# A change to a kernel

A Trainium2 kernel in raw Bass. Each change is traced through the code before it is run; then its result is given, and at the end why.

## The inputs

From the reference program:

~~~python
kernel_name = 'mk_gnn_resnorm_d4_gnn_r32_c1c59d'
~~~

The reference program's inputs, by name, type and shape:

~~~text
x: float32 [3125, 64]
src: int32 [53125]
dst: int32 [53125]
edge_weight: float32 [53125]
edge_weight1: float32 [53125, 1]
node_vec1: float32 [3125, 1]
L0_gnn_W1: float32 [64, 64]
L0_gnn_b1: float32 [64]
L0_gnn_W2: float32 [64, 64]
L0_gnn_b2: float32 [64]
L1_gnn_eW1: float32 [129, 128]
L1_gnn_eb1: float32 [128]
L1_gnn_eW2: float32 [128, 128]
L1_gnn_eb2: float32 [128]
L1_gnn_nW1: float32 [192, 128]
L1_gnn_nb1: float32 [128]
L1_gnn_nW2: float32 [128, 64]
L1_gnn_nb2: float32 [64]
L2_gnn_W1: float32 [64, 1]
L2_gnn_W2: float32 [64, 1]
L2_gnn_W3: float32 [64, 64]
L2_gnn_W4: float32 [64, 192]
L3_gnn_W: float32 [11, 64, 64]
L3_gnn_bias: float32 [64]
~~~

## The kernel

This version passes the check below. Parts that the changes do not touch are left out, as marked.

~~~python
import math
import numpy as np
import concourse.bass as bass
from concourse import mybir
from contextlib import ExitStack, contextmanager
F32, BF16, I32 = mybir.dt.float32, mybir.dt.bfloat16, mybir.dt.int32
ALU = mybir.AluOpType
ACT = mybir.ActivationFunctionType
X = mybir.AxisListType.X
P = 128
V, E, D, H = 3125, 53125, 64, 128
NB = 25
B = V // NB
CH = E // B
W = 18
# ... lines 16 to 20 left out
KMAX = 10
REC = 8
DUP = 4
WP = 7
STEP = 96
DIAG = 108
ST = 20
# ... lines 28 to 35 left out
        self.eng, self.sem, self.base, self.n = eng, sem, 0, 0
# ... lines 37 to 40 left out
    def wait(self):
        self.eng.wait_ge(self.sem, self.base + self.n)
def in_pairs(eng, count, body, last=0):
# ... lines 44 to 52 left out
def place_edges(nc, a, c, t):
    with ExitStack() as s:
        sb = lambda n, sh, d: s.enter_context(nc.sbuf_tensor(n, sh, d))
        sem = lambda n: s.enter_context(nc.semaphore(n))
# ... lines 57 to 167 left out
        d1, keyed, totals, chained, ranked, hit_ready, hit_used, slotted, placed_in, counted2, cast, cut = map(sem, (
            "place_step", "keyed", "totals", "chained", "ranked", "hit_ready", "hit_used", "slotted", "placed_in",
            "placed_sum", "weights_cast", "weights_cut"))
        SET = 5
        wins = ((0, 13), (13, NB))
        with nc.Block() as block:
            @block.vector
            def _(dve):
# ... lines 176 to 193 left out
                for g in range(0, NB, SET):
                    some, half = slice(g * W, (g + SET) * W), slice(g * W // 2, (g + SET) * W // 2)
# ... lines 196 to 268 left out
            def _(pe):
# ... lines 270 to 277 left out
                for b in range(NB):
# ... lines 279 to 281 left out
                    mine = oh[:, b * W:(b + 1) * W, :]
# ... lines 283 to 329 left out
        HOT = 11
# ... lines 331 to 338 left out
        with nc.Block() as block:
# ... lines 340 to 381 left out
            def _(act):
# ... lines 383 to 387 left out
                def body(b, k):
                    act.wait_ge(stage_set, b + 1)
                    act.wait_ge(act_ready, b)
                    for j in range(HOT, W):
                        last = nc.scalar.activation(away[:, j - HOT, :], c.iota1_bf[:], ACT.Abs,
                                                    bias=stage[:, k, j - HOT:j - HOT + 1], scale=-1.0)
# ... lines 394 to 401 left out
def edge_tables(nc, c, t, slots):
    with ExitStack() as s:
        sb = lambda n, sh, d: s.enter_context(nc.sbuf_tensor(n, sh, d))
        sem = lambda n: s.enter_context(nc.semaphore(n))
# ... lines 406 to 415 left out
        with nc.Block() as block:
# ... lines 417 to 440 left out
            def _(pe):
                for bank, (lo, hi) in enumerate(held):
                    for i in range(lo, hi):
                        f, j = divmod(i, 5)
                        if f == 0:
                            pe.wait_ge(packed, 2)
                            some = t.dense[:, 5 * j:5 * j + 5, :].rearrange("p c t -> p (c t)")
                        elif i < NB:
                            pe.wait_ge(tabbed, f)
                            some = tab[:, f - 1, 5 * j:5 * j + 5, :].rearrange("p c b -> p (c b)")
                        else:
                            pe.wait_ge(overs, 1)
                            some = over[:]
# ... lines 454 to 466 left out
def l0_inputs(nc, ctx, t):
    sb = lambda n, sh, d: ctx.enter_context(nc.sbuf_tensor(f"L0_{n}", sh, d))
    sem = lambda n: ctx.enter_context(nc.semaphore(f"L0_{n}"))
    l = Bag()
    l.W1, l.W2, l.b1, l.b2 = sb("W1", [B, D], F32), sb("W2", [P, D], F32), sb("b1", [D, 1], F32), sb("b2", [B, D], F32)
    l.groups = [range(g, min(g + 6, NB)) for g in range(0, NB, 6)]
    xa = t.xa[:].rearrange("p b d -> p (b d)")
# ... lines 474 to 477 left out
def load_xT(sp, a, l, g):
    lo, hi = l.groups[g][0] * B, (l.groups[g][-1] + 1) * B
    sp.dma_start(l.xT[g % 2][0:D, 0:hi - lo], a["xT"][:, lo:hi]).then_inc(l.xT_in[g % 2], 16)
def l1_weights(nc, ctx):
    sb = lambda n, sh, d: ctx.enter_context(nc.sbuf_tensor(f"L1_{n}", sh, d))
# ... lines 483 to 487 left out
    w.w_in = ctx.enter_context(nc.semaphore("L1_weights_in"))
# ... lines 489 to 499 left out
def count_matrices(nc, a, c, t, m2_d, rows_d, l0):
    with ExitStack() as s:
        sb = lambda n, sh, d: s.enter_context(nc.sbuf_tensor(n, sh, d))
        sem = lambda n: s.enter_context(nc.semaphore(n))
        pb = lambda n: s.enter_context(nc.psum_tensor(n, [P, 512], F32))
        NG, NU, EV, MV = len(GROUPS), 3, 7, 6
# ... lines 506 to 519 left out
        src1 = t.src1[:].rearrange("p (c b) -> p c b", b=NB)
        dst1 = t.dst1[:].rearrange("p (c b) -> p c b", b=NB)
        wparts = t.wparts[:].rearrange("p k (c b) -> p k c b", b=NB)
        with nc.Block() as block:
# ... lines 524 to 534 left out
            def _(dve):
# ... lines 536 to 550 left out
                def one_hots(k, g):
                    n, u = 2 * len(GROUPS[g]), min(g // 2, NU - 1)
                    lo = 8 * g - 16 * u
# ... lines 554 to 637 left out
            def _(sp):
# ... lines 639 to 644 left out
                def send_rows(u, m):
                    some, cut = slice(u * NB + m, (u + 1) * NB, 4), STEP * m % P
# ... lines 647 to 670 left out
        last = nc.tensor.matmul(ps[:, 0:3 * D], mat[0:B, kb, ob * B:ob * B + P],
                                parts[:, kb].rearrange("p r d -> p (r d)"), start=(kb == 0), stop=(kb == NB - 1))
    return last
def split(nc, S, parts, src, rest):
    S(nc.vector.tensor_copy(parts(0), src))
    S.wait()
    S(nc.vector.tensor_tensor(rest, src, parts(0), ALU.subtract))
    S.wait()
    S(nc.vector.tensor_copy(parts(1), rest))
    S.wait()
    return nc.vector.tensor_tensor(parts(2), rest, parts(1), ALU.subtract)
# ... lines 682 to 684 left out
def normalize(nc, dve, S, y, stats, mv, std, rstd, out, var_ready, std_ready, counted=0, known=0, chunks=1,
              chunk_done=None):
    S.wait()
    for b in range(counted, NB):
        S(nc.vector.bn_stats(stats[:, b, :], y[:, b, :]))
    S.wait()
    for b in range(known, NB):
        last = nc.vector.bn_aggr(mv[:, b, :], stats[:, b, :])
    last.then_inc(var_ready, 1)
    dve.wait_ge(var_ready, 1)
    S(nc.vector.tensor_tensor(y[:], y[:], mv[:, :, 0:1].broadcast_to([B, NB, D]), ALU.subtract))
    dve.wait_ge(std_ready, 1)
    S(nc.vector.reciprocal(rstd[:], std[:]))
    S.wait()
    for blocks in halves(chunks):
        last = nc.vector.tensor_tensor(out[:, blocks], y[:, blocks], rstd[:, blocks].unsqueeze(2).broadcast_to(
            [B, blocks.stop - blocks.start, D]), ALU.mult)
        if chunk_done:
            last.then_inc(chunk_done, 1)
    return last
def roots(nc, act, c, mv, std, var_ready, std_ready):
    act.wait_ge(var_ready, 1)
    nc.scalar.activation(std[:], mv[:, :, 1], ACT.Sqrt, bias=c.eps[0:B, :]).then_inc(std_ready, 1)
def norm_buffers(sb):
    return (sb("bn", [B, NB, 6], F32), sb("mean_var", [B, NB, 2], F32), sb("std", [B, NB], F32),
            sb("rstd", [B, NB], F32))
# ... lines 711 to 713 left out
def gcn_layers(nc, a, c, t, l0, l1):
    with ExitStack() as s:
        sb = lambda n, sh, d: s.enter_context(nc.sbuf_tensor(f"L0_{n}", sh, d))
        sem = lambda n: s.enter_context(nc.semaphore(f"L0_{n}"))
        pb = lambda n: s.enter_context(nc.psum_tensor(f"L0_{n}", [P, 512], F32))
        parts = [sb(f"gparts{i}", [B, NB, 3, D], BF16) for i in range(2)]
        xT, W1, W2, b1, b2, groups = l0.xT, l0.W1, l0.W2, l0.b1, l0.b2, l0.groups
        small_in, x_in, xT_in = l0.small_in, l0.x_in, l0.xT_in
        rest = sb("rest", [B, 6, D], F32)
        sumr = [sb(f"sumr{i}", [B, D], F32) for i in range(2)]
        hT = [sb(f"hT{i}", [P, B], F32) for i in range(2)]
        bn, mv, std, rstd = norm_buffers(sb)
        psT, psZ = ([pb(f"{n}{i}") for i in range(2)] for n in ("psT", "psZ"))
# ... lines 727 to 729 left out
        zeroed, h_ready, parts_ready, sums, summed, turned, relued, z_ready, step, xb, y2, var, root = map(
            sem, ("zeroed", "h_ready", "parts_ready", "sums_ready", "sum_kept",
                  "turned", "hidden_ready", "z_ready", "gcn_step", "x_bias", "rows_done", "var_ready", "std_ready"))
        y = t.xa
        chunks = [slice(lo, hi) for lo, hi in ((0, 8), (8, 16), (16, 23), (23, NB))]
        with nc.Block() as block:
# ... lines 736 to 831 left out
            def _(dve):
# ... lines 833 to 863 left out
                ends = [blocks.stop - 1 for blocks in chunks]
                def take_stats(b):
                    S(nc.vector.bn_stats(bn[:, b, :], y[:, b, :]))
                    S.wait()
                    last = nc.vector.bn_aggr(mv[:, b, :], bn[:, b, :])
                    if b in ends:
                        last.then_inc(var, 1)
                    else:
                        S(last)
                def scale_rows(i):
                    blocks = chunks[i]
                    some = [B, blocks.stop - blocks.start, D]
# ... lines 876 to 901 left out
def edge_network(nc, a, c, t, rows_d, m2_d, w, l2):
    HOT, DENSE = NC * P, ST * P
    EG = [list(range(g, g + 4)) for g in range(0, ST, 4)]
    def windows_of(g):
        for cc in range(NB):
            lo, hi = max(STEP * cc, 4 * P * g), min(STEP * cc + P, 4 * P * (g + 1), (ST - 1) * P)
# ... lines 908 to 911 left out
    with ExitStack() as s:
        sb = lambda n, sh, d: s.enter_context(nc.sbuf_tensor(f"L1_{n}", sh, d))
        sem = lambda n: s.enter_context(nc.semaphore(f"L1_{n}"))
        pb = lambda n: s.enter_context(nc.psum_tensor(f"L1_{n}", [P, 512], F32))
# ... lines 916 to 923 left out
        eb1, nb1, nb2, wd, eb2, w_in = w.eb1, w.nb1, w.nb2, w.wd, w.eb2, w.w_in
# ... lines 925 to 942 left out
        bn, mv, std, rstd = kept_norm_buffers(t)
        ps_pre, ps_z2, ps_agg = ([pb(f"{n}{i}") for i in range(2)] for n in ("ps_pre", "ps_z2", "ps_agg"))
        ps_n, ps_p = pb("ps_n"), pb("ps_p")
        zeroed, mix_clear, turned, x1t_ready, q_ps, q_cast, q_cut, q_done, prep, wd_set, q_tail = map(sem, (
# ... lines 947 to 956 left out
        NG = len(EG)
# ... lines 958 to 1047 left out
        with nc.Block() as block:
# ... lines 1049 to 1072 left out
            def _(pe):
# ... lines 1074 to 1076 left out
                def layer1(b, k, g):
                    bank, lo, hi = (k * NG + g) % 2, 4 * P * g, 4 * P * (g + 1)
# ... lines 1079 to 1152 left out
            def _(act):
                def stage_x(b, k):
                    nc.scalar.copy(xs[k][:], x1T[:, bass.ds(b * B, B)]).then_inc(xs_ready, 1)
# ... lines 1156 to 1169 left out
                def mid_part(b, k, g):
                    act.wait_ge(cut, done(b, g))
                    nc.scalar.copy(e2_parts[buf(k, g)][:, 1, :], e2[buf(k, g)][:]).then_inc(mid_done, 1)
                def keep_agg(b, k):
                    act.wait_ge(seg_done, NG * b + NG)
                    act.wait_ge(n1_ready, b + 1)
                    nc.scalar.copy(aggs[k][:], ps_agg[k][:, 0:B]).then_inc(agg_ready, 1)
                def node_silu(b, k):
# ... lines 1178 to 1180 left out
                    nc.scalar.activation(z1[:], ps_n[:, 0:B], ACT.Silu, bias=nb1[:]).then_inc(z1_ready, 1)
# ... lines 1182 to 1207 left out
            def _(dve):
                S = Steps(dve, step)
                def split_p(b, k):
# ... lines 1211 to 1214 left out
                    dve.wait_ge(step, 3 * b)
                    v = nc.vector
                    v.tensor_copy(pp[k][:, 0, :], ps_p[0:B, 0:H]).then_inc(step, 1)
                    dve.wait_ge(step, 3 * b + 1)
                    v.tensor_tensor(rest[0:B, 0:H], ps_p[0:B, 0:H], pp[k][:, 0, :], ALU.subtract).then_inc(step, 1)
                    dve.wait_ge(step, 3 * b + 2)
                    v.tensor_copy(pp[k][:, 1, :], rest[0:B, 0:H]).then_inc(step, 1)
                    dve.wait_ge(step, 3 * b + 3)
                    v.tensor_tensor(pp[k][:, 2, :], rest[0:B, 0:H], pp[k][:, 1, :], ALU.subtract).then_inc(p_ready, 1)
                def take_stats(b):
                    dve.wait_ge(out_kept, b + 2)
                    row = lambda x: x[:, bass.ds(b, 1), :].rearrange("p o d -> p (o d)")
                    nc.vector.bn_stats(row(bn), row(t.xa)).then_inc(stats, 1)
# ... lines 1228 to 1233 left out
                def rows_to_hot(b, k):
                    if not first(b):
                        dve.wait_ge(hot_ready, NG * (b - 1) + 1)
                    nc.vector.tensor_copy(
                        codes[k][:], t.dense[:, bass.ds(b, 1), :].rearrange("p o t -> p (o t)").unsqueeze(2)
                        .broadcast_to([P, ST, DUP])).then_inc(staged, 1)
# ... lines 1240 to 1245 left out
                def add_bias(b, k, g):
# ... lines 1247 to 1250 left out
                    nc.vector.tensor_tensor(
                        e2[buf(k, g)][:].rearrange("p (i h) -> p i h", h=H),
                        ps_z2[bank][:].rearrange("p (i h) -> p i h", h=H),
                        eb2[:].unsqueeze(1).broadcast_to([P, len(tiles), H]), ALU.add).then_inc(biased, 1)
                def cut_high(b, k, g):
                    e = e2[buf(k, g)][:]
                    dve.wait_ge(silu2_done, done(b, g))
                    nc.vector.tensor_tensor(e, e, e2_parts[buf(k, g)][:, 0, :], ALU.subtract).then_inc(cut, 1)
                def cut_mid(b, k, g):
                    part = e2_parts[buf(k, g)]
                    dve.wait_ge(mid_done, done(b, g))
                    nc.vector.tensor_tensor(part[:, 2, :], e2[buf(k, g)][:], part[:, 1, :], ALU.subtract
                                            ).then_inc(split_done, 1)
# ... lines 1264 to 1301 left out
                for g in (NG - 2, NG - 1):
                    cut_high(z, 0, g)
# ... lines 1304 to 1306 left out
                    cut_mid(z, 0, g)
                dve.wait_ge(stats, NB - 1)
                for b in range(NB - 1):
                    nc.vector.bn_aggr(mv[:, b, :], bn[:, b, :])
                keep_out(NB - 1, 0)
                take_stats(NB - 1)
                dve.wait_ge(stats, NB)
                nc.vector.bn_aggr(mv[:, NB - 1, :], bn[:, NB - 1, :])
def l2_weights(nc, ctx):
    sb = lambda n, sh, d: ctx.enter_context(nc.sbuf_tensor(f"L2_{n}", sh, d))
# ... lines 1317 to 1320 left out
    w.w_in, w.tail_in = (ctx.enter_context(nc.semaphore(n)) for n in ("L2_weights_in", "L2_tail_in"))
    return w
def load_l2_weights(sp, a, w):
    n = "L2_gnn_"
    for out_, in_ in ((w.W3T[0:D], a["W3T"]), (w.W4a[:], a["W4T"][0:D]), (w.W4b[:], a["W4T"][D:2 * D]),
                      (w.mix[0:D, 0:D], a["W4T"][2 * D:3 * D]), (w.w1c[:], a[n + "W1"]), (w.w2c[:], a[n + "W2"]),
                      (w.mix[D:D + 2, D:2 * D], a[n + "W1"].rearrange("d o -> (d o)").partition_broadcast(2))):
        sp.dma_start(out_, in_).then_inc(w.w_in, 16)
def message_layer(nc, a, c, t, m2_d, l2):
    with ExitStack() as s:
        sb = lambda n, sh, d: s.enter_context(nc.sbuf_tensor(f"L2_{n}", sh, d))
        sem = lambda n: s.enter_context(nc.semaphore(f"L2_{n}"))
        pb = lambda n: s.enter_context(nc.psum_tensor(f"L2_{n}", [P, 512], F32))
        parts = sb("parts", [B, NB, 3, D], BF16)
        base = sb("base", [B, NB, D], F32)
        x2T = [sb(f"x2T{i}", [P, 4 * B], F32) for i in range(2)]
        feat = sb("feat", [P, V], F32)
# ... lines 1338 to 1354 stand in the diff
            @block.sync
            def _(sp):
                sp.wait_ge(feat_clear, 1)
                sp.dma_start(feat[D:D + 2, :], a["node_vec1"].partition_broadcast(2)).then_inc(nv_in, 16)
                for i in range(HEAD + 3, NB):
                    for to, of in spans(t.mat[:, i, :], m2_d[i]):
                        sp.dma_start(to, of).then_inc(l2.tail_in, 16)
            @block.gpsimd
            def _(pool):
                nc.gpsimd.memset(feat[D:P], 0.0).then_inc(feat_clear, 1)
                for i in range(2):
                    nc.gpsimd.memset(x2T[i][D:P], 0.0).then_inc(zeroed, 1)
            @block.scalar
            def _(act):
                nc.scalar.activation(std[:], mv[:, :, 1], ACT.Sqrt, bias=c.eps[0:B, :]).then_inc(x2_root, 1)
                def keep_columns(g):
                    n = len(groups[g])
                    act.wait_ge(turned, g + 1)
                    if g >= 2:
                        act.wait_ge(hmu_ps, g - 1)
                    nc.scalar.copy(x2T[g % 2][0:D, 0:n * B].rearrange("p (b n) -> p b n", n=B),
                                   psT[g % 2][0:D, 0:n * P].rearrange("p (b n) -> p b n", n=P)[:, :, 0:B]
                                   ).then_inc(x2t, 1)
                def node_values(g):
                    nv = feat[D:D + 2, cols(g)]
                    nc.scalar.activation(nv, nv, ACT.Relu, scale=c.sign[D:D + 2, :]).then_inc(nv_set, 1)
                keep_columns(0)
                keep_columns(1)
                for g, blocks in enumerate(groups):
                    if 1 < g + 1 < len(groups):
                        keep_columns(g + 1)
                    act.wait_ge(hmu_ps, g + 1)
                    nc.scalar.activation(feat[0:D, cols(g)], psM[g % 2][0:D, 0:len(blocks) * B], ACT.Relu
                                         ).then_inc(hmut, 1)
                    if g == 0:
                        act.wait_ge(nv_in, 16)
# ... lines 1391 to 1397 stand in the diff
                    pe.wait_ge(x2_set, g + 1)
                    if g >= 2:
                        pe.wait_ge(x2t, g - 1)
                    for i, b in enumerate(groups[g]):
                        last = nc.tensor.transpose(psT[g % 2][0:D, i * P:i * P + B], t.xb[:, b, :], c.ident[0:B, 0:B])
                    last.then_inc(turned, 1)
# ... lines 1404 to 1411 left out
                def hidden(g):
                    n = len(groups[g])
# ... lines 1414 to 1418 left out
                pe.wait_ge(zeroed, 2)
                hidden(0)
                pe.wait_ge(g_set, 1)
                for g, blocks in enumerate(groups):
                    k, n = g % 2, len(blocks)
                    if g + 2 < len(groups):
                        turn(g + 2)
                    if g + 1 < len(groups):
                        hidden(g + 1)
                    if g >= 2:
                        pe.wait_ge(parts_ready, g - 1)
# ... lines 1430 to 1437 left out
                pe.wait_ge(parts_ready, len(groups))
                for b in range(NB):
                    if b >= 2:
                        pe.wait_ge(kept, b - 1)
                    spread(pe, nc, t.mat, b, parts, psT[b % 2]).then_inc(sums, 1)
            @block.vector
            def _(dve):
                S = Steps(dve, step)
                v = nc.vector
                def scale_rows(g):
                    blocks = slice(groups[g][0], groups[g][-1] + 1)
                    some = [B, len(groups[g]), D]
                    S(v.tensor_tensor(t.xa[:, blocks], t.xa[:, blocks], mv[:, blocks, 0:1].broadcast_to(some),
                                      ALU.subtract))
                    if g == 0:
                        dve.wait_ge(x2_root, 1)
                        S(v.reciprocal(rstd[:], std[:]))
                    S.wait()
                    v.tensor_tensor(t.xb[:, blocks], t.xa[:, blocks], rstd[:, blocks].unsqueeze(2).broadcast_to(some),
# ... lines 1457 to 1466 left out
                for g in range(2, len(groups)):
                    scale_rows(g)
                S(v.reduce_sum(we[:], t.wsum[:, :, 0:6].rearrange("p b (s r) -> p b s r", r=3), X))
# ... lines 1470 to 1473 left out
                v.tensor_copy(mix[D:D + 2, 0:D], psG[D:D + 2, 128:128 + D]).then_inc(g_set, 1)
                for g, blocks in enumerate(groups):
                    n, b = len(blocks), blocks[0]
                    dve.wait_ge(z_ps, g + 1)
                    S(v.tensor_copy(base[:, b:b + n, :], z_of(g)[:, :, D:2 * D]))
                    if g:
# ... lines 1480 to 1485 stand in the diff
                    dve.wait_ge(sums, b + 1)
                    if b >= 1:
                        dve.wait_ge(kept, b)
                    S(v.reduce_sum(r, psT[b % 2][0:B, 0:3 * D].rearrange("p (r d) -> p d r", r=3), X))
                    S.wait()
                    for i in range(2):
                        S(v.scalar_tensor_tensor(r, ge[:, i, :], we[:, b, i:i + 1], r, ALU.mult, ALU.add))
                        S.wait()
                    S(v.scalar_tensor_tensor(r, r, 0.0, base[:, b, :], ALU.max, ALU.add))
# ... lines 1495 to 1505 stand in the diff
        sem = lambda n: s.enter_context(nc.semaphore(f"L3_{n}"))
        pb = lambda n: s.enter_context(nc.psum_tensor(f"L3_{n}", [P, 512], F32))
# ... lines 1508 to 1516 stand in the diff
        rest = [spare[:, D:2 * D], spare[:, 2 * D:3 * D]]
# ... lines 1518 to 1536 stand in the diff
        with nc.Block() as block:
            @block.sync
            def _(sp):
                sp.dma_start(Wk[0:D], a["L3_gnn_W"].rearrange("k i o -> i k o")).then_inc(w_in, 16)
                sp.dma_start(bias[:], a["L3_gnn_bias"].partition_broadcast(B)).then_inc(w_in, 16)
                rows = out.rearrange("(b p) d -> p b d", p=B)
                for i, blocks in enumerate(chunks):
                    sp.wait_ge(written, i + 1)
                    sp.dma_start(rows[:, blocks], t.xb[:, blocks]).then_inc(stored, 16)
                sp.wait_ge(stored, 16 * len(chunks))
            @block.gpsimd
            def _(pool):
                nc.gpsimd.memset(Wk[D:P], 0.0).then_inc(zeroed, 1)
                nc.gpsimd.memset(x3T[D:P], 0.0).then_inc(zeroed, 1)
# ... lines 1551 to 1578 stand in the diff
                    stage(KMAX - 4 - it)
                for i, blocks in enumerate(chunks):
                    act.wait_ge(var, i + 1)
                    nc.scalar.activation(std[:, blocks], mv[:, blocks, 1], ACT.Sqrt, bias=c.eps[0:B, :]
                                         ).then_inc(root, 1)
            @block.tensor
            def _(pe):
                def turn(g):
                    if g >= 2:
                        pe.wait_ge(x3t, g - 1)
# ... lines 1589 to 1611 stand in the diff
                    for b in [NB - 1] + list(range(NB - 1)):
                        last = nc.tensor.matmul(product_of(b), x3T[:, b * B:(b + 1) * B], wk[:], start=True,
                                                stop=True)
                        if b in (NB - 1, NB - 2):
                            last.then_inc(xw_ready, 1)
                def term(it, src):
                    for b in range(NB):
                        ps = psA[(NB * src + b) % 2]
                        pe.wait_ge(bank_free, NB * it + b + 1)
                        if b == 0 and src == 0:
                            pe.wait_ge(last_kept, it + 2)
                        for kb in range(NB):
                            if b == 0:
                                pe.wait_ge(parts_ready, NB * it + kb + 1)
                            last = nc.tensor.matmul(ps[:, 0:3 * D], t.mat[0:B, kb, b * B:b * B + P],
                                                    parts[src][:, kb].rearrange("p r d -> p (r d)"),
                                                    start=(kb == 0), stop=(kb == NB - 1))
                        last.then_inc(sums, 1)
                for it in range(0, KMAX, 2):
                    products(it)
                    term(it, 0)
                    term(it + 1, 1)
            @block.vector
            def _(dve):
                S = Steps(dve, step)
# ... lines 1637 to 1663 stand in the diff
                def less(b, src):
                    half = slice((1 - src) * D, (2 - src) * D)
                    v.tensor_tensor(diff[b % 2][:], (product_of(b) if b < NB - 1 else x_last)[:, half], y[:, b, :],
                                    ALU.subtract).then_inc(xw_used, 1)
                def term(it, src):
                    S.base, S.n = start + NB * PER * it, 0
                    if src == 0:
                        dve.wait_ge(xw_ready, it + 1)
                        for i in range(2):
                            v.tensor_copy(x_last[:, i * D:(i + 1) * D], product_of(NB - 1)[:, i * D:(i + 1) * D]
                                          ).then_inc(last_kept, 1)
                        dve.wait_ge(xw_ready, it + 2)
                        dve.wait_ge(last_kept, it + 2)
                    less(0, src)
                    for b in range(NB):
                        k = b % 2
                        ps, r, d, e = psA[(NB * src + b) % 2], sumr[k][:], diff[k][:], rest[k][:]
                        p = lambda i: parts[1 - src][:, b, i, :]
                        u, mine = y[:, b, :], some[:, b:b + 1]
                        dve.wait_ge(sums, NB * it + b + 2)
                        dve.wait_ge(parts_ready, NB * it + NB + b)
                        v.reduce_sum(r, ps[0:B, 0:3 * D].rearrange("p (r d) -> p d r", r=3), X).then_inc(bank_free, 1)
                        if b + 1 < NB:
                            less(b + 1, src)
                        dve.wait_ge(bank_free, NB * it + b + 3)
                        dve.wait_ge(xw_used, NB * it + b + 2)
                        S(v.scalar_tensor_tensor(u, r, scale2[:, b:b + 1], d, ALU.mult, ALU.add))
                        S.wait()
                        S(v.tensor_scalar(p(0), u, mine, None, ALU.mult))
                        S.wait()
                        S(v.scalar_tensor_tensor(e, u, mine, p(0), ALU.mult, ALU.subtract))
# ... lines 1695 to 1697 left out
                        v.tensor_tensor(p(2), e, p(1), ALU.subtract).then_inc(parts_ready, 1)
                    assert S.n == NB * PER
                def scale_rows(i):
                    blocks = chunks[i]
                    n = blocks.stop - blocks.start
                    dve.wait_ge(var, i + 1)
                    S(v.tensor_tensor(y[:, blocks], y[:, blocks], mv[:, blocks, 0:1].broadcast_to([B, n, D]),
                                      ALU.subtract))
                    dve.wait_ge(root, i + 1)
# ... lines 1707 to 1710 left out
                def last_term(it, src):
                    S.base, S.n = start + NB * PER * it, 0
                    ends = [blocks.stop - 1 for blocks in chunks]
                    less(0, src)
                    for b in range(NB):
                        k = b % 2
                        ps, r, d, u = psA[(NB * src + b) % 2], sumr[k][:], diff[k][:], y[:, b, :]
                        dve.wait_ge(sums, NB * it + b + 2)
                        if b == 0:
                            dve.wait_ge(parts_ready, NB * it + NB)
                        S.wait()
                        v.reduce_sum(r, ps[0:B, 0:3 * D].rearrange("p (r d) -> p d r", r=3), X).then_inc(bank_free, 1)
                        if b + 1 < NB:
                            less(b + 1, src)
                        dve.wait_ge(bank_free, NB * it + b + 3)
                        dve.wait_ge(xw_used, NB * it + b + 2)
# ... lines 1727 to 1733 left out
                        if b in ends:
                            aggr.then_inc(var, 1)
# ... lines 1736 to 1755 left out
        sb = lambda n, sh, d: s.enter_context(nc.sbuf_tensor(f"{name}_{n}", sh, d))
# ... lines 1757 to 1806 left out
        sb = lambda n, sh, d: s.enter_context(nc.sbuf_tensor(f"EN_{n}", sh, d))
# ... lines 1808 to 1890 left out
def node_product(nc, name, g, terms, out, bias):
    with ExitStack() as s:
# ... lines 1893 to 1899 left out
        staged, turned, rows_t, product, kept = s.enter_context(cleared_semaphores(
# ... lines 1901 to 1940 left out
def add_and_normalize(nc, name, c, g, x, y):
    with ExitStack() as s:
        step, var, root = s.enter_context(cleared_semaphores(nc, name, "norm_step", "var_ready", "std_ready"))
# ... lines 1944 to 1952 left out
def any_order(nc, a, c, x, y, out):
    with ExitStack() as s:
        sb = lambda n, sh, d: s.enter_context(nc.sbuf_tensor(f"any_{n}", sh, d))
# ... lines 1956 to 1962 left out
        g.bn, g.mv, g.std, g.rstd = norm_buffers(sb)
# ... lines 1964 to 1966 left out
        nothing = sb("nothing", [B, H], F32)
# ... lines 1968 to 2047 left out
        with cleared_semaphores(nc, "any_L2_step", "step") as (step,), nc.Block() as block:
# ... lines 2049 to 2060 left out
        with cleared_semaphores(nc, "any_he_step", "step") as (step,), nc.Block() as block:
# ... lines 2062 to 2070 left out
        some, dinv = sb("some", [B, NB], F32), sb("dinv", [B, NB], F32)
        root_deg = sb("root_deg", [B, NB], F32)
        with cleared_semaphores(nc, "any_msg", "step", "root") as (step, droot), nc.Block() as block:
            @block.vector
            def _(dve):
                S, v = Steps(dve, step), nc.vector
                deg = acc[:, :, D + 2]
# ... lines 2078 to 2086 left out
                dve.wait_ge(droot, 1)
# ... lines 2088 to 2091 left out
            def _(act):
                act.wait_ge(step, 1)
                nc.scalar.activation(root_deg[:], dinv[:], ACT.Sqrt).then_inc(droot, 1)
        add_and_normalize(nc, "any_L2n", c, g, x, y)
        each = dinv[:].unsqueeze(2).broadcast_to([B, NB, D])
        node_product(nc, "any_L3y", g, [(x, tb("Wk")[:, KMAX, :])], y, nothing[:, 0:D])
        for k in range(KMAX - 1, -1, -1):
# ... lines 2099 to 2105 left out
            with cleared_semaphores(nc, f"any_term{k}", "step") as (step,), nc.Block() as block:
                @block.vector
                def _(dve):
                    S, v = Steps(dve, step), nc.vector
                    S(v.tensor_tensor(hx[:], acc[:, :, 0:D], each, ALU.mult))
                    S(v.tensor_tensor(hmu[:], hmu[:], y[:], ALU.subtract))
                    S.wait()
                    v.tensor_tensor(y[:], hx[:], hmu[:], ALU.add)
        with nc.Block() as block:
            @block.vector
            def _(dve):
                nc.vector.tensor_tensor(y[:], y[:], wide(tb("bias")[:]), ALU.add)
# ... lines 2118 to 2121 left out
def program(nc, a, out):
    with ExitStack() as ctx:
        sb = lambda n, sh, d: ctx.enter_context(nc.sbuf_tensor(n, sh, d))
# ... lines 2125 to 2127 left out
        c.row1, c.sign = sb("row1", [P, 1], F32), sb("sign", [P, 1], F32)
        c.ident, c.ident_bf = sb("ident", [P, P], F32), sb("ident_bf", [P, P], BF16)
        c.placed_i = sb("placed_i", [1, 1], I32)
        c.eps = sb("eps", [P, 1], F32)
        t.src1 = sb("src1", [P, NT], F32)
        t.dense = sb("dense", [P, NB, ST], BF16)
# ... lines 2134 to 2139 stand in the diff
        with ExitStack() as right:
            t.dst1 = right.enter_context(nc.sbuf_tensor("dst1", [P, NT], F32, side="right"))
            t.wparts = right.enter_context(nc.sbuf_tensor("wparts", [P, WP, NT], BF16, side="right"))
            with nc.sbuf_tensor("slots", [P, NB, NC * REC], BF16) as slots:
                t.slots = slots
                place_edges(nc, a, c, t)
# ... lines 2146 to 2161 left out
            with nc.Else():
                any_order(nc, a, c, t.xb, t.xa, out)
# ... lines 2164 to 2186 left out
~~~

## The check

Each version is built for the chip and then run in the instruction-level simulator with its race detector on. The run must end, and the outputs must be finite and agree with the reference within bounds. A version can fail by a data race, a semaphore race, a deadlock, NaN or inf, wrong values, a read of memory that it has not written, or a refusal by the build. The simulator fills memory that was never written with NaN and refuses most reads of bytes that still belong to an earlier tile.

## Change 1, to the kernel above

~~~diff
--- before.py
+++ after.py
@@ -1338,17 +1338,18 @@
         mix, W3T, W4a, W4b, w1c, w2c = l2.mix, l2.W3T, l2.W4a, l2.W4b, l2.w1c, l2.w2c
         w1pm, w2pm, ge = sb("w1pm", [D, D + 2], F32), sb("w2pm", [D, 2, B], F32), sb("ge", [B, 2, D], F32)
         we = sb("we", [B, NB, 2], F32)
-        sumr = [sb(f"sumr{i}", [B, D], F32) for i in range(2)]
+        sumr = [sb("sumr0", [B, D], F32), t.dense[0:B].rearrange("p b t -> p (b t)").bitcast(F32)[:, 0:D]]
         rest = t.src1[0:B, 10 * NB:10 * NB + 4 * D].rearrange("p (b d) -> p b d", d=D)
         bn, mv, std, rstd = kept_norm_buffers(t)
         psT, psM, psZ = ([pb(f"{n}{i}") for i in range(2)] for n in ("psT", "psM", "psZ"))
         psG = pb("psG")
         (feat_clear, zeroed, nv_in, x2_root, x2_set, turned, x2t, hmu_ps, hmut, z_ps, parts_ready, nv_set, w_set, g_ps, g_set, sums,
-         kept, var, root, step) = map(sem, (
+         kept, var, root, centred, x3_set, deg_set, droot, deg_step, step) = map(sem, (
              "feat_clear", "zeroed", "nv_in", "x2_root", "x2_set", "x2_turned", "x2T_ready", "hmu_product", "hmuT_ready", "z_product",
              "parts_ready", "nv_set", "w_parts", "g_product", "g_set", "sums_ready", "rows_kept", "var_ready",
-             "std_ready", "msg_step"))
+             "std_ready", "centred", "x3_set", "deg_set", "deg_root", "degrees_done", "msg_step"))
         groups = [range(g, min(g + 4, NB)) for g in range(0, NB, 4)]
+        chunks = [slice(lo, hi) for lo, hi in ((0, 6), (6, 12), (12, 18), (18, 23), (23, NB))]
         cols = lambda g: slice(groups[g][0] * B, (groups[g][-1] + 1) * B)
         z_of = lambda g: psZ[g % 2][0:B, 0:len(groups[g]) * 2 * D].rearrange("p (b d) -> p b d", d=2 * D)
         with nc.Block() as block:
@@ -1391,7 +1392,20 @@
                         node_values(0)
                     if g + 1 < len(groups):
                         node_values(g + 1)
-                roots(nc, act, c, mv, std, var, root)
+                act.wait_ge(deg_set, 1)
+                nc.scalar.activation(t.root_deg[:], t.scale2[:], ACT.Sqrt).then_inc(droot, 1)
+                act.wait_ge(deg_step, 1)
+                for i, blocks in enumerate(chunks):
+                    act.wait_ge(var, i + 1)
+                    nc.scalar.activation(std[:, blocks], mv[:, blocks, 1], ACT.Sqrt, bias=c.eps[0:B, :]
+                                         ).then_inc(root, 1)
+                    act.wait_ge(centred, i + 1)
+                    for b in range(blocks.start, blocks.stop):
+                        last = nc.scalar.mul(t.xb[:, b, :], t.xa[:, b, :], rstd[:, b:b + 1])
+                    last.then_inc(x3_set, 1)
+                    act.wait_ge(x3_set, i + 1)
+                    for b in range(blocks.start, blocks.stop):
+                        nc.scalar.mul(t.xa[:, b, :], t.xb[:, b, :], t.scale[:, b:b + 1])
             @block.tensor
             def _(pe):
                 def turn(g):
@@ -1480,6 +1494,29 @@
                         dve.wait_ge(parts_ready, g)
                     split(nc, S, lambda r: parts[:, b:b + n, r, :], z_of(g)[:, :, 0:D], rest[:, 0:n, :]
                           ).then_inc(parts_ready, 1)
+                deg = t.wsum[:, :, WP - 1]
+                S(v.tensor_scalar(t.some[:], deg, 0.0, None, ALU.is_gt))
+                v.tensor_scalar(t.scale2[:], deg, 1.0, None, ALU.max).then_inc(deg_set, 1)
+                dve.wait_ge(droot, 1)
+                S(v.reciprocal(t.scale2[:], t.scale2[:]))
+                v.reciprocal(t.scale[:], t.root_deg[:]).then_inc(deg_step, 1)
+                ends = [blocks.stop - 1 for blocks in chunks]
+                def take_stats(b):
+                    S(v.bn_stats(bn[:, b, :], t.xa[:, b, :]))
+                    S.wait()
+                    last = v.bn_aggr(mv[:, b, :], bn[:, b, :])
+                    if b in ends:
+                        last.then_inc(var, 1)
+                    else:
+                        S(last)
+                def centre(i):
+                    blocks = chunks[i]
+                    dve.wait_ge(var, i + 1)
+                    S(v.tensor_tensor(t.xa[:, blocks], t.xa[:, blocks], mv[:, blocks, 0:1].broadcast_to(
+                        [B, blocks.stop - blocks.start, D]), ALU.subtract))
+                    dve.wait_ge(root, i + 1)
+                    S.wait()
+                    v.reciprocal(rstd[:, blocks], std[:, blocks]).then_inc(centred, 1)
                 dve.wait_ge(parts_ready, len(groups))
                 for b in range(NB):
                     r = sumr[b % 2][:]
@@ -1495,11 +1532,13 @@
                     S.wait()
                     v.scalar_tensor_tensor(t.xa[:, b, :], r, 0.0, t.xb[:, b, :], ALU.max, ALU.add).then_inc(kept, 1)
                     if b >= 1:
-                        S(v.bn_stats(bn[:, b - 1, :], t.xa[:, b - 1, :]))
-                    if b >= 2:
-                        S(v.bn_aggr(mv[:, b - 2, :], bn[:, b - 2, :]))
+                        dve.wait_ge(kept, b)
+                        take_stats(b - 1)
+                    if b >= 2 and b - 2 in ends:
+                        centre(ends.index(b - 2))
                 dve.wait_ge(kept, NB)
-                normalize(nc, dve, S, t.xa, bn, mv, std, rstd, t.xb, var, root, NB - 1, NB - 2)
+                take_stats(NB - 1)
+                centre(len(chunks) - 1)
 def polynomial_layer(nc, a, c, t, out):
     with ExitStack() as s:
         sb = lambda n, sh, d: s.enter_context(nc.sbuf_tensor(f"L3_{n}", sh, d))
@@ -1508,9 +1547,8 @@
         parts = [sb(f"parts{i}", [B, NB, 3, D], BF16) for i in range(2)]
         x3T = sb("x3T", [P, V], F32)
         Wk, bias, w_in = sb("Wk", [P, KMAX + 1, D], F32), sb("bias", [B, D], F32), sem("weights_in")
-        some, root_deg, scale = sb("some", [B, NB], F32), sb("root_deg", [B, NB], F32), sb("scale", [B, NB], F32)
+        some, root_deg, scale2 = t.some, t.root_deg, t.scale2
         wk = sb("wk", [P, 2 * D], F32)
-        safe, scale2 = sb("safe", [B, NB], F32), sb("scale2", [B, NB], F32)
         sumr = [sb(f"sumr{i}", [B, D], F32) for i in range(2)]
         spare = t.dense[0:B].rearrange("p b t -> p (b t)").bitcast(F32)
         diff = [sb("diff0", [B, D], F32), spare[:, 0:D]]
@@ -1518,19 +1556,21 @@
         old = lambda lo, hi: t.src1[0:B, lo * NB:hi * NB].rearrange("p (b s) -> p b s", s=hi - lo)
         bn, mv = old(0, 6), old(6, 8)
         std, rstd = t.src1[0:B, 8 * NB:9 * NB], t.src1[0:B, 9 * NB:10 * NB]
-        scaled = t.src1[0:B, 10 * NB:10 * NB + 4 * D].rearrange("p (b d) -> p b d", d=D)
-        x_last = t.src1[0:B, 10 * NB + 4 * D:10 * NB + 6 * D]
+        scaled = [t.src1[0:B, i * 4 * D:(i + 1) * 4 * D].rearrange("p (b d) -> p b d", d=D) for i in range(2)]
+        x_last = t.src1[0:B, 8 * D:10 * D]
         psA = [pb(f"psA{i}") for i in range(2)]
         psX = [pb(f"psX{i}") for i in range(6)]
         psT, psY = psX[0:2], psX[2:4]
         product_of = lambda b: (psX[b // 4][0:B, b % 4 * 2 * D:(b % 4 + 1) * 2 * D] if b < 24 else
                                 psA[0][0:B, 256:256 + 2 * D])
-        (zeroed, turned, x3t, wk_set, wk_staged, last_kept, deg_set, droot, scaled_in, y_ps, parts_ready, sums, bank_free, xw_ready, xw_used, var,
+        (zeroed, turned, x3t, wk_set, wk_staged, last_kept, masked, y_kept, cut, mid_done, y_ps, parts_ready, sums, bank_free, xw_ready, xw_used, var,
          root, step, written, stored) = map(sem, (
-             "zeroed", "x3_turned", "x3T_ready", "Wk_scaled", "wk_staged", "last_kept", "deg_set", "deg_root", "x3_scaled", "y_product", "parts_ready",
+             "zeroed", "x3_turned", "x3T_ready", "Wk_scaled", "wk_staged", "last_kept", "masked", "y_kept", "high_cut", "mid_done", "y_product", "parts_ready",
              "sums_ready", "bank_read", "xw_ready", "xw_used", "var_ready", "std_ready", "poly_step", "out_written",
              "out_stored"))
         groups = [range(g, min(g + 4, NB)) for g in range(0, NB, 4)]
+        blocks_of = lambda g: slice(groups[g][0], groups[g][-1] + 1)
+        y_of = lambda g: psY[g % 2][0:B, 0:len(groups[g]) * D].rearrange("p (b d) -> p b d", d=D)
         y = t.xa
         PER = 4
         chunks = [slice(lo, hi) for lo, hi in ((0, 6), (6, 12), (12, 18), (18, 23), (23, NB))]
@@ -1551,28 +1591,45 @@
             @block.scalar
             def _(act):
                 scale_weights = lambda k: nc.scalar.mul(Wk[0:D, k, :], Wk[0:D, k, :], 1.0 / math.factorial(k))
-                act.wait_ge(zeroed, 2)
-                act.wait_ge(deg_set, 1)
-                nc.scalar.activation(root_deg[:], safe[:], ACT.Sqrt).then_inc(droot, 1)
-                for g, blocks in enumerate(groups):
-                    n = len(blocks)
-                    if g == 2:
-                        act.wait_ge(w_in, 32)
-                        scale_weights(KMAX).then_inc(wk_set, 1)
-                    act.wait_ge(turned, g + 1)
-                    nc.scalar.copy(x3T[0:D, 4 * g * B:(4 * g + n) * B].rearrange("p (b n) -> p b n", n=B),
-                                   psT[g % 2][0:D, 0:n * P].rearrange("p (b n) -> p b n", n=P)[:, :, 0:B]
-                                   ).then_inc(x3t, 1)
-                for k in range(1, KMAX):
-                    last = scale_weights(k)
-                last.then_inc(wk_set, 1)
                 def stage(first):
                     for i in range(2):
                         nc.scalar.copy(wk[:, i * D:(i + 1) * D],
                                        Wk[:, bass.ds(first + i, 1), :].rearrange("p o d -> p (o d)")
                                        ).then_inc(wk_staged, 1)
+                def keep_columns(g):
+                    n = len(groups[g])
+                    act.wait_ge(turned, g + 1)
+                    nc.scalar.copy(x3T[0:D, 4 * g * B:(4 * g + n) * B].rearrange("p (b n) -> p b n", n=B),
+                                   psT[g % 2][0:D, 0:n * P].rearrange("p (b n) -> p b n", n=P)[:, :, 0:B]
+                                   ).then_inc(x3t, 1)
+                def keep_y(g):
+                    act.wait_ge(masked, g + 1)
+                    nc.scalar.copy(y[:, blocks_of(g), :], y_of(g)).then_inc(y_kept, 1)
+                def mid_part(g):
+                    act.wait_ge(cut, g + 1)
+                    nc.scalar.copy(parts[0][:, blocks_of(g), 1, :], scaled[g % 2][:, 0:len(groups[g]), :]
+                                   ).then_inc(mid_done, 1)
+                keep_columns(0)
+                act.wait_ge(w_in, 32)
+                scale_weights(KMAX).then_inc(wk_set, 1)
+                keep_columns(1)
+                for k in (KMAX - 2, KMAX - 1):
+                    last = scale_weights(k)
+                last.then_inc(wk_set, 1)
+                for g in range(len(groups)):
+                    if g + 2 < len(groups):
+                        keep_columns(g + 2)
+                    if g >= 1:
+                        mid_part(g - 1)
+                    keep_y(g)
                 act.wait_ge(wk_set, 2)
+                act.wait_ge(zeroed, 2)
                 stage(KMAX - 2)
+                mid_part(len(groups) - 1)
+                for k in range(1, KMAX - 2):
+                    last = scale_weights(k)
+                last.then_inc(wk_set, 1)
+                act.wait_ge(wk_set, 3)
                 with act.Fori(0, KMAX - 2, 2) as it:
                     it = it.with_bounds(min_val=0, max_val=KMAX - 4)
                     act.wait_ge(sums, NB * it + NB + 1)
@@ -1589,23 +1646,24 @@
                     for i, b in enumerate(groups[g]):
                         last = nc.tensor.transpose(psT[g % 2][0:D, i * P:i * P + B], y[:, b, :], c.ident[0:B, 0:B])
                     last.then_inc(turned, 1)
-                pe.wait_ge(zeroed, 2)
-                pe.wait_ge(scaled_in, 1)
                 turn(0)
                 turn(1)
+                pe.wait_ge(zeroed, 2)
                 pe.wait_ge(wk_set, 1)
                 for g, blocks in enumerate(groups):
                     if g + 2 < len(groups):
                         turn(g + 2)
                     pe.wait_ge(x3t, g + 1)
                     if g >= 2:
-                        pe.wait_ge(parts_ready, 4 * (g - 1))
+                        pe.wait_ge(masked, g - 1)
+                        pe.wait_ge(y_kept, g - 1)
                     for i, b in enumerate(blocks):
                         last = nc.tensor.matmul(psY[g % 2][0:B, i * D:(i + 1) * D], x3T[:, b * B:(b + 1) * B],
                                                 Wk[:, KMAX, :], start=True, stop=True)
                     last.then_inc(y_ps, 1)
                 pe.sem_inc(sums, 1)
-                pe.wait_ge(parts_ready, NB)
+                pe.wait_ge(masked, len(groups))
+                pe.wait_ge(y_kept, len(groups))
                 def products(it):
                     pe.wait_ge(wk_staged, it + 2)
                     pe.wait_ge(xw_used, NB * it + 1)
@@ -1637,27 +1695,28 @@
                 v = nc.vector
                 dve.sem_inc(bank_free, 2)
                 dve.sem_inc(xw_used, 1)
-                deg = t.wsum[:, :, WP - 1]
-                S(v.tensor_scalar(some[:], deg, 0.0, None, ALU.is_gt))
-                v.tensor_scalar(safe[:], deg, 1.0, None, ALU.max).then_inc(deg_set, 1)
-                dve.wait_ge(droot, 1)
-                S(v.reciprocal(scale2[:], safe[:]))
-                S(v.reciprocal(scale[:], root_deg[:]))
-                S.wait()
-                v.tensor_tensor(y[:], t.xb[:], scale[:].unsqueeze(2).broadcast_to([B, NB, D]), ALU.mult
-                                ).then_inc(scaled_in, 1)
-                for g, blocks in enumerate(groups):
-                    n, b = len(blocks), blocks[0]
+                def cut_high(g):
+                    n, at, mine = len(groups[g]), scaled[g % 2][:, 0:len(groups[g]), :], blocks_of(g)
                     dve.wait_ge(y_ps, g + 1)
-                    if g:
-                        dve.wait_ge(parts_ready, 4 * g)
-                    y_in = psY[g % 2][0:B, 0:n * D].rearrange("p (b d) -> p b d", d=D)
-                    S(v.tensor_tensor(scaled[:, 0:n, :], y_in, some[:, b:b + n].unsqueeze(2).broadcast_to([B, n, D]),
-                                      ALU.mult))
-                    S(v.tensor_copy(y[:, b:b + n, :], y_in))
+                    if g >= 2:
+                        dve.wait_ge(parts_ready, 4 * (g - 1))
+                    v.tensor_tensor(at, y_of(g), some[:, mine].unsqueeze(2).broadcast_to([B, n, D]), ALU.mult
+                                    ).then_inc(masked, 1)
+                    dve.wait_ge(masked, g + 1)
+                    S(v.tensor_copy(parts[0][:, mine, 0, :], at))
                     S.wait()
-                    split(nc, S, lambda r: parts[0][:, b:b + n, r, :], scaled[:, 0:n, :], scaled[:, 0:n, :]
-                          ).then_inc(parts_ready, n)
+                    v.tensor_tensor(at, at, parts[0][:, mine, 0, :], ALU.subtract).then_inc(cut, 1)
+                def cut_mid(g):
+                    n, at, mine = len(groups[g]), scaled[g % 2][:, 0:len(groups[g]), :], blocks_of(g)
+                    dve.wait_ge(mid_done, g + 1)
+                    dve.wait_ge(cut, g + 1)
+                    v.tensor_tensor(parts[0][:, mine, 2, :], at, parts[0][:, mine, 1, :], ALU.subtract
+                                    ).then_inc(parts_ready, n)
+                for g in range(len(groups)):
+                    cut_high(g)
+                    if g >= 1:
+                        cut_mid(g - 1)
+                cut_mid(len(groups) - 1)
                 dve.wait_ge(w_in, 32)
                 S(v.tensor_tensor(t.xb[:], t.xb[:], bias[:].unsqueeze(1).broadcast_to([B, NB, D]), ALU.add))
                 start = S.n
@@ -2134,6 +2193,7 @@
         t.wsum = sb("wsum", [B, NB, WP], F32)
         rows_d = nc.dram_tensor("rows_d", [5 * NT * P], BF16).ap()
         m2_d = nc.dram_tensor("m2_d", [NB, B, MW], BF16).ap()
+        t.some, t.root_deg, t.scale, t.scale2 = (sb(n, [B, NB], F32) for n in ("some", "root_deg", "scale", "scale2"))
         t.xa, t.xb = sb("xa", [B, NB, D], F32), sb("xb", [B, NB, D], F32)
         t.rows = t.xa[:].rearrange("p b d -> p (b d)").bitcast(BF16).rearrange("p (i r) -> p i r", r=P)
         t.over_rows = t.wsum[:].rearrange("p b w -> p (b w)").bitcast(BF16)[:, 0:P]
~~~

### Trace

1. The diff in order.
   - message_layer setup: `sumr[1]` moves into `t.dense`. Semaphores `centred, x3_set, deg_set, droot, deg_step` and a five-slice `chunks` are new.
   - message_layer Scalar queue: `roots` is replaced by a degree root and, per chunk, a root, a write of `t.xb` and a write of `t.xa`.
   - message_layer Vector queue: adds degree work on `t.some`, `t.scale2`, `t.scale`, plus `take_stats` and `centre`. The `normalize` call goes.
   - polynomial_layer setup: `some, root_deg, scale2` come from `t`, `scaled` becomes two buffers in `t.src1`, and `x_last` moves. Semaphores `masked, y_kept, cut, mid_done` are new.
   - polynomial_layer Scalar, Tensor and Vector queues: the split of y becomes a two-engine pipeline.
   - program: four [B, NB] F32 tensors are added.

2. Names and sizes. The message_layer semaphore tuple has 25 targets and 25 names; polynomial_layer has 21 and 21. `t.dense[0:B]` holds 25·20 bf16 = 1000 bytes, so 250 F32, and columns 0:64 fit. New `scaled` covers src1 columns 0–255 and 256–511, and `x_last` covers 512–639. The old `x_last` ended at 250 + 384 = 634. NT is a multiple of 25 because `src1` is viewed as `(c b)` with b = 25, so NT ≥ 650 and 640 fits. The four new tensors cost 400 bytes per partition; polynomial_layer drops five such buffers and message_layer drops 256 bytes. The total is not formable from the printed lines.

3. Degrees. Vector writes `t.scale2` and raises `deg_set`; Scalar waits `deg_set, 1`, writes `t.root_deg` and raises `droot`; Vector waits `droot, 1` and then inverts `scale2` in place. Could the inversion overtake Scalar's read? `droot` is on that reading instruction, and the Trainium skill says an engine-attached increment fires on completion, so it cannot. `t.scale` is released by `deg_step`, which Scalar awaits before using it.

4. Statistics loop. The chunk ends are 5, 11, 17, 22, 24. At b = 6 `take_stats(5)` raises `var` to 1; at b = 7 `centre(0)` runs. At b = 13, 19 and 24 `centre` 1, 2 and 3 run. After the loop `take_stats(24)` raises `var` to 5 and `centre(4)` follows. Does `var` cover the earlier `mv` rows? Each non-end `bn_aggr` is counted by `S(last)`, and the next `S.wait()` collects it before the end row's `bn_aggr`. Row 0 of a chunk is thus finished when `var` rises.

5. Does `centre` against Scalar deadlock? For chunk i Scalar raises `root` to i+1 after `var`, then awaits `centred` i+1. Vector awaits `root` i+1 and then raises `centred`. Scalar reaches chunk i+1 after its own multiplications, which await only its own `x3_set`. No cycle exists.

6. Is `t.xb` overwritten while still needed? At b = 7 Vector has awaited `kept, 7`, so the residual reads of rows 0–6 are finished, and chunk 0 needs 0–5. For chunk 3 b = 24 gives `kept, 24`, covering rows through 23. The last chunk follows `kept, NB`. Tensor's transposes of `t.xb` finished before Scalar's `turned` waits. Vector's centring is collected by `S.wait()` before `centred`. Scalar's second pass over `t.xa` awaits `x3_set, i+1` on the chunk's last multiplication, and the Trainium skill gives that engine a strict FIFO. Vector never touches that chunk of `xa` again.

7. Values: `xb = (x − mean)·rstd` and then `xa = xb·scale`. The old second layer began with y = `xb`·scale in `t.xa`, so the quantities agree, and `t.xb` still supplies the final residual. `nc.scalar.mul` with a [B,1] operand is legal as a per-partition scale, since the Trainium skill allows pointer operands for it.

8. Polynomial start. `scaled_in` is removed; `y` now comes from the previous layer's block, whose end separates the layers as it did for `t.xb`. Transposes need only `y` and `ident`, so moving `zeroed, 2` after `turn(1)` harms nothing: the matmuls reading `x3T[D:P]` and `Wk[D:P]` come after it, and Scalar awaits it before `stage`.

9. The pipeline by hand. Tensor g = 0: `turn(2)` needs `x3t` 1, then a product, `y_ps` 1. g = 1: `turn(3)` needs `x3t` 2. g = 2: `turn(4)` needs `x3t` 3, from `keep_columns(2)` in Scalar's trip 0, then `masked` 1 and `y_kept` 1. Scalar trip 0 ends with `keep_y(0)` after `masked` 1, which Vector's `cut_high(0)` gives from `y_ps` 1. Trip 1: `keep_columns(3)`, `mid_part(0)` after `cut` 1, `keep_y(1)` after `masked` 2. Vector: `cut_high(1)` needs `y_ps` 2, then `cut_mid(0)` needs `mid_done` 1. Last: g = 6 has one block; `masked` 7, `y_kept` 7, then `mid_part(6)` after `stage`, `cut_mid(6)`. `parts_ready` totals 6·4 + 1 = 25. It advances throughout.

10. PSUM collisions? Scalar's read of `psY` awaits the Vector read through `masked`, and the Tensor rewrite awaits both. `products` writes `psX[0:4]` after `masked` 7, `y_kept` 7 and `x3t` 7.

11. `scaled` reuse: `cut_high(2)` awaits `parts_ready` 4, raised by `cut_mid(0)`, which itself awaited `mid_done` 1. So both readers of buffer 0 are finished. For g = 6 the value is 20, through `cut_mid(4)`, which is right.

12. `y` is now written by Scalar, while Vector's `less(0, src)` reads it. No direct `y_kept` wait stands on Vector. However it first awaits `xw_ready, it + 2`; that is raised by products issued after Tensor awaited `y_kept, 7`. This closes it. Term matmuls wait for `parts_ready` kb+1, so dropping the wait for NB is harmless.

13. Weights: powers 8, 9 are scaled before `wk_set` 2 and `stage(8)`; powers 1–7 are scaled before `wk_set` 3 and the loop. Power 0 divides by 1. `start = S.n` follows the new counts, so `S.base` stays consistent. L3's `bn` overlaps `scaled`, but is written only in the last term.

14. Weighing: the riskiest new access is Vector reading Scalar-written `y`, closed by Tensor's `y_kept` wait feeding `xw_ready`. What remains is the unformed space total and hidden uses of the removed `scale` and `safe`. No printed line fails, so the forecast is a pass.

Verdict before the run: it passes the check (chance of passing: 83 in 100).

### Result

The version passed the check. It also gave the right result on a Trainium2 chip.

## Why change 1 passed

A near version failed with a data race:

~~~text
PsumBankConflict: PSUM bank conflict (core 0): Activation READ(L3_psX2) and the earlier DVE READ(L3_psX2) both use PSUM bank 4, partitions 0-31, and nothing orders them: the earlier instruction is DVE instruction #1803 and engine Activation is only synchronized with DVE instructions through #1802.
Prior Instruction I-16579 : DVE TensorTensor wait:S[L3_y_product]>=1 out=[dt.float32@src1_set:[[650, 125], [1, 256]]] in=[dt.float32@L3_psX2_set:[[512, 125], [1, 256]], dt.float32@some_set:[[25, 125], [1, 4], [0, 64]]] op=AluOpType.mult  update:S[L3_masked]++1
[cut]
~~~

From that version to this one:

~~~diff
--- before.py
+++ after.py
@@ -1604,5 +1604,5 @@
                                    ).then_inc(x3t, 1)
                 def keep_y(g):
-                    act.wait_ge(y_ps, g + 1)
+                    act.wait_ge(masked, g + 1)
                     nc.scalar.copy(y[:, blocks_of(g), :], y_of(g)).then_inc(y_kept, 1)
                 def mid_part(g):
~~~

The likeliest break is the new sharing of a product bank. The old kernel read `psY` for both the mask and the kept y on the Vector queue, so no second engine read it. The change gives `keep_y` to Scalar, and both engines now read the same bank of `psY`.

The line that keeps this right is `act.wait_ge(masked, g + 1)`. `masked` is raised by the very instruction in `cut_high` that reads `y_of(g)`, so Scalar reads only after Vector's read has completed.

The near version waited on `y_ps`, which says only that the product was written. Its message names the pair: Activation READ of `L3_psX2` and DVE READ #1803, in bank 4, partitions 0-31. #1803 is the `op=AluOpType.mult` that waits for `S[L3_y_product]>=1` and raises `S[L3_masked]`: the first group's mask. Activation was synchronized only through #1802.

The deciding rule is in the message and in the Trainium skill's PSUM page: two engines on one bank and quadrant collide, reads against reads included. Tensor's rewrite is held by both `masked` and `y_kept`, so neither reader meets it.

The trace in hindsight. The forecast was right. Step 10 decided it: Scalar's `psY` read awaits Vector's through `masked`, and the near version's message tests that wait; that Tensor awaits both is read from the code. The recounts agree: 25 and 21 semaphores, `centre` at b = 7, 13, 19 and 24, and `parts_ready` 6·4 + 1 = 25. Step 14's open doubts, the space total and hidden uses of `scale` and `safe`, rested on left-out lines; the build and pass settle them. Step 13's claim that `bn` is written only in the last term also leans partly on left-out lines.

To carry over. When a change moves one of two reads of a PSUM bank to another engine, check that what the second reader waits for also shows the first reader's instruction complete, as a semaphore raised by that instruction does here; a wait on a matmul that was itself issued without waiting for the first read does not show it.
